# A change to a kernel

A Trainium2 kernel in raw Bass. Each change is traced through the code before it is run; then its result is given, and at the end why.

## The inputs

From the reference program:

~~~python
kernel_name = 'mk_adj_seq_d1_adj_r2_2829be'
_drawn_inputs = setup_inputs
def setup_inputs(seed: int=0):
    np.random.seed(seed)
    _w = jnp.asarray
    def _rec_inputs():
        import jax
        import jax.numpy as jnp
        _gk = jax.random.key(seed)
        x = 7.22e-05 + 1 * jax.random.normal(jax.random.fold_in(_gk, 1), (8, 1024, 256), jnp.float32)
        _a = jax.random.bernoulli(jax.random.fold_in(_gk, 2), 0.00390625, (8, 1024, 1024))
        adj = _a.astype(jnp.int32)
        return (x, adj)
    x, adj = _rec_inputs()
    def _L0_gnn_setup():
        import jax, jax.numpy as jnp
        import numpy as np
        B, N, E, FF, L = (8, 1024, 256, 128, 2)
        LN_EPS = 1e-05
        SCALE = float(np.sqrt(FF))
        def layer_norm(x, g, b):
            m = jnp.mean(x, axis=-1, keepdims=True)
            v = jnp.mean(jnp.square(x - m), axis=-1, keepdims=True)
            return (x - m) * jax.lax.rsqrt(v + LN_EPS) * g + b
        key = jax.random.key(seed)
        ks = jax.random.split(key, 9)
        s = 0.02
        node_fts = jax.random.normal(ks[0], (B, N, E), jnp.float32)
        rel_edges = jax.random.randint(ks[1], (B, N, N), 0, 2, jnp.int32)
        Wq = jax.random.normal(ks[2], (L, FF, E), jnp.float32) * s
        bq = jnp.zeros((L, FF), jnp.float32)
        Wk = jax.random.normal(ks[3], (L, FF, E), jnp.float32) * s
        bk = jnp.zeros((L, FF), jnp.float32)
        Wc = jax.random.normal(ks[4], (L, E, E), jnp.float32) * s
        ln_g = jnp.ones((L, E), jnp.float32)
        ln_b = jnp.zeros((L, E), jnp.float32)
        return {'node_fts': node_fts, 'rel_edges': rel_edges, 'Wq': Wq, 'bq': bq, 'Wk': Wk, 'bk': bk, 'Wc': Wc, 'ln_g': ln_g, 'ln_b': ln_b}
    _L0_gnn_all = _L0_gnn_setup()
    _L0_gnn_in = {k: v for k, v in _L0_gnn_all.items() if k in ('Wq', 'bq', 'Wk', 'bk', 'Wc', 'ln_g', 'ln_b')}
    del _L0_gnn_all
    return {'x': x, 'adj': adj, 'L0_gnn_Wq': _L0_gnn_in['Wq'], 'L0_gnn_bq': _L0_gnn_in['bq'], 'L0_gnn_Wk': _L0_gnn_in['Wk'], 'L0_gnn_bk': _L0_gnn_in['bk'], 'L0_gnn_Wc': _L0_gnn_in['Wc'], 'L0_gnn_ln_g': _L0_gnn_in['ln_g'], 'L0_gnn_ln_b': _L0_gnn_in['ln_b']}
def setup_inputs(seed=0):
    import zlib
    import numpy as np
    out = dict(_drawn_inputs(seed))
    spreads = {'L0_gnn_bq': (0.0, 0.8),
     'L0_gnn_bk': (0.0, 0.8),
     'L0_gnn_ln_g': (1.0, 0.2),
     'L0_gnn_ln_b': (0.0, 0.1)}
    factors = {'L0_gnn_Wq': 2.953, 'L0_gnn_Wk': 2.811}
    for name, (base, spread) in spreads.items():
        noise = np.random.default_rng([zlib.crc32(name.encode()), seed]).standard_normal(out[name].shape)
        drawn = base * np.exp(spread * noise) if base else spread * noise
        out[name] = jnp.asarray(drawn.astype(out[name].dtype))
    for name, factor in factors.items():
        out[name] = (out[name] * factor).astype(out[name].dtype)
    return out
~~~

## The kernel

This version passes the check below.

~~~python
import concourse.bass as bass
from concourse import mybir
from contextlib import ExitStack
def gnn_kernel(nc, x, adj, wq, bq, wk, bk, wc, ln_g, ln_b, out):
    fp32 = mybir.dt.float32
    fp32r = mybir.dt.float32r
    bf16 = mybir.dt.bfloat16
    fp16 = mybir.dt.float16
    int32 = mybir.dt.int32
    ALU = mybir.AluOpType
    ACT = mybir.ActivationFunctionType
    AX = mybir.AxisListType
    P = 128
    NG, N, D = x.shape
    L, F, _ = wq.shape
    TILES = N // P
    DT = D // P
    PAIRS = NG // 2
    HALF = N // 2
    BANK = 512
    STAGES = 2 * L
    STEPS = STAGES * TILES
    EPS = 1e-5
    PENALTY = -1e30
    SCALE = float(F) ** 0.5
    NO_EDGE = -PENALTY / SCALE / 2
    SCHEDULE = [[("z", 2, 0), ("xT", 0, 1)], [("z", 3, 0), ("xT", 1, 1)], [("q", 0, 1)], [("k", 0, 1), ("xT", 2, 1)],
                [("z", 0, 1)], [("z", 1, 1), ("xT", 3, 1)], [("k", 1, 1)], [("q", 1, 1)]]
    AHEAD = [("wqk", 0), ("xT", 0), ("xT", 1), ("xT", 2), ("xT", 3), ("q", 0), ("k", 0), ("k", 1), ("wc", 0),
             ("q", 1)]
    FIRST_Q = AHEAD.index(("q", 0))
    BEHIND = [("wqk", 1), ("wc", 1), ("z", 0), ("z", 1)]
    FIRST_GROUPS = len(AHEAD + BEHIND)
    WIDE = FIRST_GROUPS + len(SCHEDULE[0])
    GROUPS = sum(map(len, SCHEDULE))
    WARM_UP = 7
    ADJ_RING = 4
    FIRST_ADJ = 8
    RING = 4
    LAG = 3
    UP = 2.0 ** 15
    EXPONENT = 0x7F800000
    ONE_BIT = 2.0 ** 23
    SMALLEST = 2.0 ** -90
    NORM_REACH = float(D) ** 0.5
    x_v = x.rearrange("g (j a p) d -> g j p a d", p=P, a=2)
    out_v = out.rearrange("g (j a p) d -> g j p a d", p=P, a=2)
    adj_v = adj.rearrange("g (t p) i -> g t p i", p=P)
    ctx = ExitStack()
    with ctx:
        def sb(name, shape, dt=fp32):
            return ctx.enter_context(nc.sbuf_tensor(name, shape, dt))
        def pb(name, shape):
            return ctx.enter_context(nc.psum_tensor(name, shape, fp32))
        def sem(name):
            return ctx.enter_context(nc.semaphore(name))
        def split(name, shape):
            return sb(name + "_high", shape, fp32r), sb(name + "_low", shape, fp32r)
        ident = sb("ident", [P, P])
        bq_sb = sb("bq_sb", [P, L])
        bk_sb = sb("bk_sb", [P, L])
        gain = sb("gain", [P, L, D])
        shift = sb("shift", [P, L, D])
        minus_half = sb("minus_half", [P, 1])
        eps = sb("eps", [P, 1])
        table_loaded = sb("table_loaded", [P, 1])
        wqk = [split(f"wqk{k}", [P, 2, DT * F]) for k in range(L)]
        wcT = [split(f"wcT{k}", [P, DT, D]) for k in range(L)]
        nodes = [sb(f"nodes{s}", [P, TILES, D]) for s in range(4)]
        penalty = [sb(f"penalty{s}", [P, TILES, N], bf16) for s in range(2)]
        adj_in = sb("adj_in", [P, ADJ_RING, N], int32)
        spare = [nodes[2 + h][:, :, :].rearrange("p t d -> p (t d)").bitcast(int32) for h in range(2)]
        adj_slot = [adj_in[:, r, :] for r in range(ADJ_RING)] + \
            [spare[h][:, N * i:N * (i + 1)] for h in range(2) for i in range(2)]
        xT = split("xT", [P, DT, N])
        q = [split(f"q{s}", [P, N]) for s in range(2)]
        k = [split(f"k{s}", [P, N]) for s in range(2)]
        z = [sb(f"z{s}", [P, TILES, 2, D], fp16) for s in range(2)]
        masked_scores = sb("masked_scores", [P, N])
        halves16 = [sb(f"halves16_{s}", [P, 2, N], fp16) for s in range(2)]
        landing = [sb(f"landing{s}", [P, N]) for s in range(RING)]
        halvesT = [landing[s][:, :].bitcast(fp16).rearrange("p (c o) -> p c o", o=P) for s in range(RING)]
        wqk_in = landing[0][:, :].rearrange("p (l m d) -> p l m d", l=L, m=2)
        wc_in = landing[1][:, :].rearrange("p (l a d) -> p l a d", l=L, a=DT)
        peaks = sb("peaks", [P, 2, TILES // 2])
        peaks16 = sb("peaks16", [P, (1 + L) * P], bf16)
        spread16 = sb("spread16", [P, 1 + L, P], bf16)
        sums = sb("sums", [P, L])
        top = sb("top", [P, 1 + L])
        later_top = sb("later_top", [P, 3])
        bound = sb("bound", [P, NG + 1])
        exponent = sb("exponent", [P, NG + 1], int32)
        z_up = sb("z_up", [P, NG + 1])
        z_down = sb("z_down", [P, NG + 1])
        neg_max = sb("neg_max", [P, RING])
        row_sum = sb("row_sum", [P, RING])
        inverse = sb("inverse", [P, RING])
        has_edge = sb("has_edge", [P, RING])
        weight = sb("weight", [P, RING])
        y = sb("y", [P, RING, D])
        stats = sb("stats", [P, RING, 6])
        moments = sb("moments", [P, RING, 2])
        var_eps = sb("var_eps", [P, 1])
        rstd = sb("rstd", [P, 1])
        last_var_eps = sb("last_var_eps", [P, 2])
        last_rstd = sb("last_rstd", [P, 2])
        normed = sb("normed", [P, D])
        centred = sb("centred", [P, D])
        scores_ps = pb("scores_ps", [P, N])
        probs_ps = pb("probs_ps", [P, N])
        ctx_ps = [pb(f"ctx_ps{s}", [P, BANK]) for s in range(2)]
        proj_ps = [pb(f"proj_ps{s}", [P, BANK]) for s in range(2)]
        wqk_arrived = [sem(f"wqk_arrived{k}") for k in range(L)]
        wc_arrived = sem("wc_arrived")
        biases_in = sem("biases_in")
        vectors_in = sem("vectors_in")
        constants = sem("constants")
        x_in = [[sem(f"x_in{s}{j}") for j in range(TILES // 2)] for s in range(4)]
        stored = [[sem(f"stored{s}{j}") for j in range(TILES // 2)] for s in range(4)]
        adj_arrived = [sem(f"adj_arrived{r}") for r in range(FIRST_ADJ)]
        penalties = sem("penalties")
        early_penalties = sem("early_penalties")
        proj_made = sem("proj_made")
        proj_high = sem("proj_high")
        proj_split = sem("proj_split")
        scores_made = sem("scores_made")
        masked = sem("masked")
        probs_made = sem("probs_made")
        highs16_made = sem("highs16_made")
        lows16_made = sem("lows16_made")
        transposed = [sem(f"transposed{r}") for r in range(RING)]
        peaks_made = sem("peaks_made")
        sums_made = sem("sums_made")
        sums_laid = sem("sums_laid")
        peaks_laid = sem("peaks_laid")
        spread = sem("spread")
        tops_made = sem("tops_made")
        later_tops = sem("later_tops")
        scale_step = sem("scale_step")
        scaled = sem("scaled")
        ctx_made = sem("ctx_made")
        inverted = sem("inverted")
        weighted = sem("weighted")
        y_made = sem("y_made")
        stats_made = sem("stats_made")
        moments_made = sem("moments_made")
        norm_step = sem("norm_step")
        last_var_made = sem("last_var_made")
        last_rstd_made = sem("last_rstd_made")
        last_norm_step = sem("last_norm_step")
        last_tiles_made = sem("last_tiles_made")
        nodes_made = sem("nodes_made")
        block = ctx.enter_context(nc.Block())
        def dest(kind, j, s, part):
            if kind == "wqk":
                return wqk[j][part][:, :, :]
            if kind == "wc":
                return wcT[j][part][:, :, :]
            if kind == "xT":
                return xT[part][:, :, 2 * P * j:2 * P * (j + 1)]
            if kind == "z":
                return z[s % 2][:, 2 * j:2 * j + 2, part, :]
            return {"q": q, "k": k}[kind][s % 2][part][:, HALF * j:HALF * (j + 1)]
        def node_set(p, s):
            return (p + s // STAGES) % 2 * 2 + s % 2
        def scale_of(p, s):
            return 2 * (p + s // STAGES) + s % 2 if s % STAGES < 2 else NG
        def scaled_at(i):
            return {0: 2, NG: 4}.get(i, 2 * (i + 2))
        def peaks_in(p, last, g):
            s, t = g // TILES, g % TILES
            if p == 0 and g < 2:
                return [(0, 1, 2 * t + i) for i in range(2)]
            if s == 2 and not last:
                return [(p + 1, t % 2, t // 2)]
            return []
        def laid_in(p, last, g):
            return [2 * of + side for of, side, j in peaks_in(p, last, g) if j == TILES // 2 - 1]
        EARLY = TILES
        def make_penalty(engine, wait_ge, p, n, made):
            if n < 2 * TILES:
                r, loads = n % FIRST_ADJ, n // FIRST_ADJ + 1
            else:
                r, loads = n % ADJ_RING, 2 + 4 * p + (n - 2 * TILES) // ADJ_RING + 1
            wait_ge(adj_arrived[r], 16 * loads)
            engine.tensor_scalar(penalty[n // TILES % 2][:, n % TILES, :], adj_slot[r], 0.0, PENALTY,
                                 ALU.is_equal, ALU.mult).then_inc(made, 1)
        def bank(n):
            return (proj_ps + ctx_ps)[n % 4] if n < WIDE else proj_ps[n % 2]
        def bank_free(n):
            return n - 3 if n < WIDE else n - 1
        def bank_as(n, kind):
            ps = bank(n)[:, :]
            return ps if kind in ("q", "k") else ps.rearrange("p (a c) -> p a c", a=2)
        PAIR_GROUPS = STAGES * GROUPS
        def stage_groups(last, s):
            return [(kind, j, s + on) for step in SCHEDULE for kind, j, on in step
                    if not (last and s + on >= STAGES)]
        def groups_of(last, g):
            s, t = g // TILES, g % TILES
            made = stage_groups(last, s)
            first = [(kind, j, 0, len(AHEAD) + i) for i, (kind, j) in enumerate(BEHIND)] if g == 0 else []
            return first + [(kind, j, s + on, FIRST_GROUPS + s * GROUPS + made.index((kind, j, s + on)))
                            for kind, j, on in SCHEDULE[t] if (kind, j, s + on) in made]
        AHEAD_GROUPS = [(kind, j, 0, i) for i, (kind, j) in enumerate(AHEAD)]
        def split_with(last, kind, j, s):
            if s == 0 and (kind, j) in AHEAD + BEHIND:
                return (AHEAD + BEHIND).index((kind, j)) + 1
            made_in = s if (kind, j, 0) in [group for step in SCHEDULE for group in step] else s - 1
            return FIRST_GROUPS + made_in * GROUPS + stage_groups(last, made_in).index((kind, j, s)) + 1
        FIRST = range(TILES)
        BODY = range(TILES, STEPS + TILES)
        def exists(p, last, u):
            return u >= 0 and not (last and u >= STEPS)
        @block.sync
        def _(sp):
            def load_adj(graph, t, r):
                sp.dma_start(adj_slot[r], adj_v[graph, t]).then_inc(adj_arrived[r], 16)
            def load_x(p, side, j):
                into = node_set(p, side)
                sp.dma_start(nodes[into][:, 2 * j:2 * j + 2, :], x_v[2 * p + side, j]).then_inc(x_in[into][j], 16)
            def spread_peaks(graph, rows):
                sp.wait_ge(peaks_laid, graph + 1)
                if graph > 0:
                    sp.wait_ge(tops_made, graph)
                sp.dma_start_transpose(spread16[:, 0:rows, :], peaks16[:, 0:rows * P]).then_inc(spread, 16)
            def transpose(p, v):
                sp.wait_ge(lows16_made, p * STEPS + (v + 1))
                if v >= RING:
                    sp.wait_ge(ctx_made, p * STEPS + (v - RING + 1))
                sp.dma_start_transpose(halvesT[v % RING],
                                       halves16[v % 2][:, :, :].rearrange("p a i -> p (a i)")
                                       ).then_inc(transposed[v % RING], 16)
            def step(p, last, g):
                s, t = g // TILES, g % TILES
                pair = [(side, (g - TILES * (2 + side) - 7) // 2) for side in range(2)
                        if (g - TILES * (2 + side) - 7) % 2 == 0
                        and 0 <= g - TILES * (2 + side) - 7 < TILES]
                for side, j in pair:
                    if last and side == 1 and j == TILES // 2 - 1:
                        sp.wait_ge(last_tiles_made, 2)
                    else:
                        sp.wait_ge(nodes_made, p * STEPS + (TILES * (2 + side) + 2 * j + 2))
                    made = node_set(p, side)
                    sp.dma_start(out_v[p * 2 + side, j],
                                 nodes[made][:, 2 * j:2 * j + 2, :]).then_inc(stored[made][j], 16)
                if exists(p, last, g - 1):
                    transpose(p, g - 1)
                for graph in laid_in(p, last, g - 1):
                    spread_peaks(graph, 1)
                if s == 1 and not last and t >= TILES // 2:
                    for side in range(2):
                        if p > 0:
                            sp.wait_ge(stored[node_set(p + 1, side)][t - TILES // 2], 16 * ((p + 1) // 2))
                        load_x(p + 1, side, t - TILES // 2)
                if s == 4 and not last and t < ADJ_RING:
                    sp.wait_ge(penalties, p * 16 + (24 + t + 1 - EARLY))
                    load_adj(p * 2 + 3, ADJ_RING + t, t)
                if s == 1 and not last and t < ADJ_RING:
                    sp.wait_ge(penalties, p * 16 + (16 - EARLY))
                    sp.wait_ge(early_penalties, EARLY)
                    load_adj(p * 2 + 2, t, t)
                if s == 3 and not last:
                    sp.wait_ge(penalties, p * 16 + (16 + t + 1 - EARLY))
                    load_adj(p * 2 + (2 if t < ADJ_RING else 3), (ADJ_RING + t) % TILES, t % ADJ_RING)
            def load_wqk(layer):
                for m, w in enumerate((wq, wk)):
                    sp.dma_start(wqk_in[:, layer, m, :], w[layer]).then_inc(wqk_arrived[layer], 16)
            load_wqk(0)
            for j in range(TILES // 2):
                load_x(0, 0, j)
            for layer in range(L):
                sp.dma_start(wc_in[:, layer], wc[layer].rearrange("(a p) d -> p a d", p=P)).then_inc(wc_arrived, 16)
            for t in range(ADJ_RING):
                load_adj(0, t, t)
            for layer in range(1, L):
                load_wqk(layer)
            for j in range(TILES // 2):
                load_x(0, 1, j)
            for t in range(ADJ_RING, FIRST_ADJ):
                load_adj(0, t, t)
            sp.wait_ge(sums_laid, L)
            spread_peaks(0, 1 + L)
            for g in FIRST:
                for n in range(2 * g - 2, 2 * g):
                    if 0 <= n < FIRST_ADJ:
                        sp.wait_ge((early_penalties, penalties)[n % 2], n // 2 + 1)
                        load_adj(1, n, n)
                step(0, False, g)
            for p in range(PAIRS):
                for g in BODY:
                    step(p, p == PAIRS - 1, g)
            for made in range(4):
                for j in range(TILES // 2):
                    sp.wait_ge(stored[made][j], 16 * PAIRS // 2)
        @block.gpsimd
        def _(pool):
            nc.gpsimd.memset(ident[:, :], 0.0).then_inc(constants, 1)
            pool.wait_ge(constants, 1)
            nc.gpsimd.affine_select(out=ident[:, :], in_=ident[:, :], compare_op=ALU.not_equal, fill=1.0,
                                    base=0, pattern=[[-1, P]], channel_multiplier=1).then_inc(constants, 1)
            nc.gpsimd.memset(minus_half[:, :], -0.5).then_inc(constants, 1)
            nc.gpsimd.memset(eps[:, :], EPS).then_inc(constants, 1)
            with nc.allow_non_contiguous_dma(reason="a few bias values, once"):
                for b_sb, b in ((bq_sb, bq), (bk_sb, bk)):
                    pool.dma_start(b_sb[:, :], b.rearrange("l f -> f l")).then_inc(biases_in, 16)
            for n in range(0, 2 * TILES, 2):
                make_penalty(nc.gpsimd, pool.wait_ge, 0, n, early_penalties)
                if n == 0:
                    for v_sb, v in ((gain, ln_g), (shift, ln_b)):
                        pool.dma_start(v_sb[:, :, :], v[None, :, :].to_broadcast([P, L, D])).then_inc(vectors_in, 16)
            pool.wait_ge(vectors_in, 32)
            pool.wait_ge(constants, 4)
            def norm(p, u):
                s, t = u // TILES, u % TILES
                layer, r = s // 2, u % RING
                done = p * (STEPS * 5) + 5 * u
                pool.wait_ge(moments_made, p * STEPS + (u + 1))
                nc.gpsimd.tensor_tensor(var_eps[:, :], moments[:, r, 1:2], eps[:, :],
                                        ALU.add).then_inc(norm_step, 1)
                pool.wait_ge(norm_step, done + 1)
                nc.gpsimd.tensor_tensor(rstd[:, :], var_eps[:, :], minus_half[:, :],
                                        ALU.pow).then_inc(norm_step, 1)
                nc.gpsimd.tensor_tensor(centred[:, :], y[:, r, :], moments[:, r, 0:1].to_broadcast([P, D]),
                                        ALU.subtract).then_inc(norm_step, 1)
                pool.wait_ge(norm_step, done + 3)
                nc.gpsimd.tensor_tensor(normed[:, :], centred[:, :], rstd[:, :].to_broadcast([P, D]),
                                        ALU.mult).then_inc(norm_step, 1)
                pool.wait_ge(norm_step, done + 4)
                nc.gpsimd.tensor_tensor(centred[:, :], normed[:, :], gain[:, layer, :],
                                        ALU.mult).then_inc(norm_step, 1)
                pool.wait_ge(norm_step, done + 5)
                nc.gpsimd.tensor_tensor(nodes[node_set(p, s)][:, t, :], centred[:, :], shift[:, layer, :],
                                        ALU.add).then_inc(nodes_made, 1)
            for p in range(PAIRS - 1):
                for u in range(STEPS):
                    norm(p, u)
            for u in range(STEPS - 2):
                norm(PAIRS - 1, u)
            for i in range(2):
                u = STEPS - 2 + i
                pool.wait_ge(moments_made, (PAIRS - 1) * STEPS + u + 1)
                nc.gpsimd.tensor_tensor(last_var_eps[:, i:i + 1], moments[:, u % RING, 1:2], eps[:, :],
                                        ALU.add).then_inc(last_var_made, 1)
                pool.wait_ge(last_var_made, i + 1)
                nc.gpsimd.tensor_tensor(last_rstd[:, i:i + 1], last_var_eps[:, i:i + 1], minus_half[:, :],
                                        ALU.pow).then_inc(last_rstd_made, 1)
        @block.scalar
        def _(act):
            act.wait_ge(constants, 2)
            nc.scalar.activation(table_loaded[:, :], ident[:, 0:1], ACT.Exp)
            def projections(p, groups):
                for kind, j, s, n in groups:
                    act.wait_ge(proj_made, p * PAIR_GROUPS + (n + 1))
                    bias = {"q": bq_sb, "k": bk_sb}.get(kind)
                    layer = s // 2 % L
                    if kind == "z":
                        i = scale_of(p, s)
                        act.wait_ge(scaled, scaled_at(i))
                        nc.scalar.activation(dest(kind, j, s, 0), bank_as(n, kind), ACT.Identity,
                                             scale=z_up[:, i:i + 1]).then_inc(proj_high, 1)
                        continue
                    nc.scalar.activation(dest(kind, j, s, 0), bank_as(n, kind), ACT.Identity,
                                         bias=0.0 if bias is None else bias[:, layer:layer + 1],
                                         ).then_inc(proj_high, 1)
            def step(p, last, g):
                if exists(p, last, g):
                    r = g % RING
                    act.wait_ge(masked, p * STEPS + (g + 1))
                    if g > 0:
                        act.wait_ge(lows16_made, p * STEPS + g)
                    nc.scalar.activation(probs_ps[:, :], masked_scores[:, :], ACT.Exp,
                                         bias=neg_max[:, r:r + 1], scale=-1.0,
                                         accum_out=row_sum[:, r:r + 1]).then_inc(probs_made, 1)
                projections(p, groups_of(last, g))
                if exists(p, last, g):
                    act.wait_ge(probs_made, p * STEPS + (g + 1))
                    if g >= 2:
                        act.wait_ge(transposed[(g - 2) % RING], 16 * ((p * STEPS + g - 2) // RING + 1))
                    nc.scalar.activation(halves16[g % 2][:, 0, :], probs_ps[:, :], ACT.Identity,
                                         scale=UP).then_inc(highs16_made, 1)
            projections(0, AHEAD_GROUPS[:FIRST_Q])
            act.wait_ge(biases_in, 32)
            projections(0, AHEAD_GROUPS[FIRST_Q:])
            for g in FIRST:
                step(0, False, g)
            for p in range(PAIRS):
                for g in BODY:
                    step(p, p == PAIRS - 1, g)
        @block.vector
        def _(dve):
            def projections(p, groups):
                for kind, j, s, n in groups:
                    dve.wait_ge(proj_high, p * PAIR_GROUPS + (n + 1))
                    high, low = dest(kind, j, s, 0), dest(kind, j, s, 1)
                    if kind == "z":
                        i = scale_of(p, s)
                        dve.wait_ge(scaled, scaled_at(i))
                        nc.vector.scalar_tensor_tensor(out=low, in0=bank_as(n, kind), scalar=z_up[:, i:i + 1],
                                                       in1=high, op0=ALU.mult, op1=ALU.subtract).then_inc(proj_split, 1)
                        continue
                    high = high.bitcast(fp32)
                    if kind in ("q", "k"):
                        bias, layer = {"q": bq_sb, "k": bk_sb}[kind], s // 2 % L
                        nc.vector.scalar_tensor_tensor(out=low, in0=bank_as(n, kind), scalar=bias[:, layer:layer + 1],
                                                       in1=high, op0=ALU.add, op1=ALU.subtract).then_inc(proj_split, 1)
                    else:
                        nc.vector.tensor_tensor(low, bank_as(n, kind), high, ALU.subtract).then_inc(proj_split, 1)
            def chunk_peak(p, side, j):
                held = node_set(p, side)
                dve.wait_ge(x_in[held][j], 16 * (p // 2 + 1))
                if p > 0:
                    dve.wait_ge(tops_made, 2 * (p - 1) + side + 1)
                nc.vector.tensor_reduce(out=peaks[:, side, j:j + 1],
                                        in_=nodes[held][:, 2 * j:2 * j + 2, :].rearrange("p a d -> p (a d)"),
                                        axis=AX.X, op=ALU.max, apply_absolute_value=True).then_inc(peaks_made, 1)
            def lay_peaks(graph):
                side = graph % 2
                dve.wait_ge(peaks_made, 4 * graph + 4 if graph < 2 else 8 * (graph // 2) + 7 + side)
                if graph > 0:
                    dve.wait_ge(spread, 16 * graph)
                nc.vector.tensor_copy(peaks16[:, 0:P].rearrange("p (j r) -> p j r", j=TILES // 2),
                                      peaks[:, side, :, None].to_broadcast([P, TILES // 2, 2 * P // TILES])
                                      ).then_inc(peaks_laid, 1)
            def scale(i, reach, layer, nth):
                nc.vector.tensor_scalar(bound[:, i:i + 1], reach, top[:, 1 + layer:2 + layer], SMALLEST,
                                        ALU.mult, ALU.max).then_inc(scale_step, 1)
                dve.wait_ge(scale_step, 2 * nth + 1)
                nc.vector.tensor_single_scalar(exponent[:, i:i + 1], bound[:, i:i + 1].bitcast(int32), EXPONENT,
                                               ALU.bitwise_and).then_inc(scale_step, 1)
                dve.wait_ge(scale_step, 2 * nth + 2)
                nc.vector.tensor_scalar(z_up[:, i:i + 1].bitcast(int32), exponent[:, i:i + 1], -1.0, 268 * ONE_BIT,
                                        ALU.mult, ALU.add).then_inc(scaled, 1)
                nc.vector.tensor_scalar(z_down[:, i:i + 1].bitcast(int32), exponent[:, i:i + 1], 1.0, -29 * ONE_BIT,
                                        ALU.mult, ALU.add).then_inc(scaled, 1)
            def layer_scale():
                dve.wait_ge(vectors_in, 32)
                for at, v_sb in ((0, gain), (1, shift)):
                    nc.vector.tensor_reduce(out=later_top[:, at:at + 1], in_=v_sb[:, 0, :], axis=AX.X, op=ALU.max,
                                            apply_absolute_value=True).then_inc(later_tops, 1)
                dve.wait_ge(later_tops, 2)
                nc.vector.tensor_scalar(later_top[:, 2:3], later_top[:, 0:1], NORM_REACH, later_top[:, 1:2],
                                        ALU.mult, ALU.add).then_inc(later_tops, 1)
                dve.wait_ge(later_tops, 3)
                scale(NG, later_top[:, 2:3], 1, 1)
            def graph_scale(graph):
                dve.wait_ge(spread, 16 * (graph + 1))
                nc.vector.tensor_reduce(out=bound[:, graph:graph + 1], in_=spread16[:, 0, :], axis=AX.X,
                                        op=ALU.max).then_inc(tops_made, 1)
                dve.wait_ge(tops_made, graph + 1)
                scale(graph, bound[:, graph:graph + 1], 0, graph + 1)
            def step(p, last, g):
                s, t = g // TILES, g % TILES
                u, v = g - LAG - 1, g - 2
                if exists(p, last, g):
                    if s == 0:
                        dve.wait_ge((early_penalties, penalties)[t % 2], t // 2 + 1)
                    elif t == 0 and s % STAGES < 2:
                        if s == 1:
                            dve.wait_ge(early_penalties, EARLY)
                        dve.wait_ge(penalties, p * 16 + (16 * (s // STAGES) + 8 * (s % STAGES + 1) - EARLY))
                    if g > 0:
                        dve.wait_ge(probs_made, p * STEPS + g)
                    dve.wait_ge(scores_made, p * STEPS + (g + 1))
                    r = g % RING
                    nc.vector.tensor_tensor_reduce(out=masked_scores[:, :], in0=scores_ps[:, :],
                                                   in1=penalty[s % 2][:, t, :], scale=-1.0 / SCALE, scalar=3e38,
                                                   op0=ALU.add, op1=ALU.min,
                                                   accum_out=neg_max[:, r:r + 1]).then_inc(masked, 1)
                if exists(p, last, v):
                    r = v % RING
                    dve.wait_ge(probs_made, p * STEPS + (v + 1))
                    nc.vector.reciprocal(inverse[:, r:r + 1], row_sum[:, r:r + 1]).then_inc(inverted, 1)
                    i = scale_of(p, v // TILES)
                    dve.wait_ge(scaled, scaled_at(i))
                    nc.vector.tensor_scalar(has_edge[:, r:r + 1], neg_max[:, r:r + 1], NO_EDGE, z_down[:, i:i + 1],
                                            ALU.is_lt, ALU.mult).then_inc(inverted, 1)
                if exists(p, last, u):
                    r = u % RING
                    dve.wait_ge(ctx_made, p * STEPS + (u + 1))
                    dve.wait_ge(weighted, p * STEPS + (u + 1))
                    if u >= RING:
                        dve.wait_ge(nodes_made, p * STEPS + (u - RING + 1))
                    nc.vector.scalar_tensor_tensor(out=y[:, r, :], in0=ctx_ps[u % 2][:, 0:D],
                                                   scalar=weight[:, r:r + 1],
                                                   in1=nodes[node_set(p, u // TILES)][:, u % TILES, :],
                                                   op0=ALU.mult, op1=ALU.add).then_inc(y_made, 1)
                if exists(p, last, v):
                    r = v % RING
                    dve.wait_ge(inverted, 2 * (p * STEPS + v) + 2)
                    nc.vector.tensor_tensor(weight[:, r:r + 1], inverse[:, r:r + 1], has_edge[:, r:r + 1],
                                            ALU.mult).then_inc(weighted, 1)
                if exists(p, last, u):
                    r = u % RING
                    dve.wait_ge(y_made, p * STEPS + (u + 1))
                    nc.vector.bn_stats(stats[:, r, :], y[:, r, :]).then_inc(stats_made, 1)
                if p == 0 and g == 0:
                    dve.wait_ge(spread, 16)
                    nc.vector.tensor_reduce(out=top[:, :], in_=spread16[:, :, :], axis=AX.X,
                                            op=ALU.max).then_inc(tops_made, 1)
                    dve.wait_ge(tops_made, 1)
                    scale(0, top[:, 0:1], 0, 0)
                if s == 0:
                    make_penalty(nc.vector, dve.wait_ge, p, 2 * t + 1, penalties)
                if s in (3, 4) and not last:
                    make_penalty(nc.vector, dve.wait_ge, p, 2 * TILES + TILES * (s - 3) + t, penalties)
                if exists(p, last, u):
                    r = u % RING
                    dve.wait_ge(stats_made, p * STEPS + (u + 1))
                    nc.vector.bn_aggr(moments[:, r, :], stats[:, r, :]).then_inc(moments_made, 1)
                for of, side, j in peaks_in(p, last, g):
                    chunk_peak(of, side, j)
                for graph in laid_in(p, last, g):
                    lay_peaks(graph)
                if p == 0 and g == 2:
                    layer_scale()
                for graph in laid_in(p, last, g - 3):
                    graph_scale(graph)
                projections(p, groups_of(last, g))
                if exists(p, last, g):
                    dve.wait_ge(highs16_made, p * STEPS + (g + 1))
                    nc.vector.scalar_tensor_tensor(out=halves16[g % 2][:, 1, :], in0=probs_ps[:, :], scalar=UP,
                                                   in1=halves16[g % 2][:, 0, :],
                                                   op0=ALU.mult, op1=ALU.subtract).then_inc(lows16_made, 1)
            for group in AHEAD_GROUPS[:FIRST_Q]:
                projections(0, [group])
                if group[0] == "xT":
                    chunk_peak(0, 0, group[1])
            lay_peaks(0)
            dve.wait_ge(wc_arrived, 16 * L)
            nc.vector.tensor_reduce(out=sums[:, :], in_=wc_in, axis=AX.XY, op=ALU.add,
                                    apply_absolute_value=True).then_inc(sums_made, 1)
            dve.wait_ge(sums_made, 1)
            for layer in range(L):
                nc.vector.tensor_copy(peaks16[:, (1 + layer) * P:(2 + layer) * P],
                                      sums[:, layer:layer + 1].to_broadcast([P, P])).then_inc(sums_laid, 1)
            dve.wait_ge(biases_in, 32)
            projections(0, AHEAD_GROUPS[FIRST_Q:])
            for g in FIRST:
                step(0, False, g)
            for p in range(PAIRS):
                for g in BODY:
                    step(p, p == PAIRS - 1, g)
            for i in range(2):
                r, t = (STEPS - 2 + i) % RING, TILES - 2 + i
                dve.wait_ge(last_rstd_made, i + 1)
                nc.vector.tensor_scalar(y[:, r, :], y[:, r, :], moments[:, r, 0:1], last_rstd[:, i:i + 1],
                                        ALU.subtract, ALU.mult).then_inc(last_norm_step, 1)
                dve.wait_ge(vectors_in, 32)
                dve.wait_ge(last_norm_step, 2 * i + 1)
                nc.vector.tensor_tensor(y[:, r, :], y[:, r, :], gain[:, L - 1, :],
                                        ALU.mult).then_inc(last_norm_step, 1)
                dve.wait_ge(last_norm_step, 2 * i + 2)
                nc.vector.tensor_tensor(nodes[node_set(PAIRS - 1, 1)][:, t, :], y[:, r, :], shift[:, L - 1, :],
                                        ALU.add).then_inc(last_tiles_made, 1)
        @block.tensor
        def _(pe):
            def product(ps, terms):
                for i, (a, b) in enumerate(terms):
                    last = nc.tensor.matmul(ps, a, b, start=i == 0, stop=i == len(terms) - 1)
                return last
            def three(high_low_a, high_low_b):
                (ah, al), (bh, bl) = high_low_a, high_low_b
                return [(ah, bh), (ah, bl), (al, bh)]
            def projection(p, last, kind, j, s, n):
                layer = s // 2 % L
                free = bank_free(n)
                if kind in ("q", "k"):
                    free = max(free, split_with(last, "xT", 2 * j + 1, s))
                if kind == "z":
                    free = max(free, split_with(last, "xT", j, s))
                if s == 0 and kind in ("q", "z"):
                    free = max(free, split_with(last, "wqk" if kind == "q" else "wc", 0, 0))
                if free > 0:
                    pe.wait_ge(proj_split, p * PAIR_GROUPS + free)
                if kind in ("wqk", "wc"):
                    if kind == "wqk":
                        pe.wait_ge(wqk_arrived[j], 32)
                    else:
                        pe.wait_ge(wc_arrived, 16 * L)
                    for a in range(2):
                        for d in range(DT):
                            src = wqk_in[:, j, a, d * P:(d + 1) * P] if kind == "wqk" else \
                                wc_in[:, j, a, d * P:(d + 1) * P]
                            at = (a * DT + d) * P if kind == "wqk" else d * D + a * P
                            done = nc.tensor.transpose(bank(n)[:, at:at + P], src, ident[:, :])
                elif kind == "xT":
                    held = node_set(p, s)
                    if layer == 0:
                        pe.wait_ge(x_in[held][j], 16 * ((p + s // STAGES) // 2 + 1))
                    else:
                        pe.wait_ge(nodes_made, p * STEPS + (TILES * (s - 2) + 2 * j + 2))
                    for a in range(2):
                        for d in range(DT):
                            done = nc.tensor.transpose(bank_as(n, kind)[:, d, a * P:(a + 1) * P],
                                                       nodes[held][:, 2 * j + a, d * P:(d + 1) * P], ident[:, :])
                elif kind == "z":
                    high_low_w = wcT[layer]
                    for a in range(2):
                        c = (2 * j + a) * P
                        done = product(bank(n)[:, a * D:(a + 1) * D],
                                       [pair for d in range(DT)
                                        for pair in three([part[:, d, c:c + P] for part in xT],
                                                          [part[:, d, :] for part in high_low_w])])
                else:
                    m = 0 if kind == "q" else 1
                    done = product(bank(n)[:, :],
                                   [pair for d in range(DT)
                                    for pair in three([part[:, m, d * F:(d + 1) * F] for part in wqk[layer]],
                                                      [part[:, d, HALF * j:HALF * (j + 1)] for part in xT])])
                done.then_inc(proj_made, 1)
            def step(p, last, g):
                s, t = g // TILES, g % TILES
                side = s % 2
                if exists(p, last, g):
                    if t == 0:
                        pe.wait_ge(proj_split, p * PAIR_GROUPS + max(split_with(last, "k", 1, s),
                                                                     split_with(last, "q", 0, s)))
                    if t == TILES // 2:
                        pe.wait_ge(proj_split, p * PAIR_GROUPS + split_with(last, "q", 1, s))
                    if g > 0:
                        pe.wait_ge(masked, p * STEPS + g)
                    rows = slice(t * P, (t + 1) * P)
                    (qh, ql), (kh, kl) = q[side], k[side]
                    halves = [(scores_ps[:, HALF * h:HALF * (h + 1)], slice(HALF * h, HALF * (h + 1)))
                              for h in range(2)]
                    for ps, cols in halves:
                        nc.tensor.matmul(ps, qh[:, rows], kh[:, cols], start=True, stop=False)
                        nc.tensor.matmul(ps, qh[:, rows], kl[:, cols], start=False, stop=False)
                    for ps, cols in halves:
                        done = nc.tensor.matmul(ps, ql[:, rows], kh[:, cols], start=False, stop=True)
                    done.then_inc(scores_made, 1)
                for group in groups_of(last, g):
                    projection(p, last, *group)
                u = g - LAG
                if exists(p, last, u):
                    if u % TILES == 0:
                        pe.wait_ge(proj_split, p * PAIR_GROUPS + split_with(last, "z", 3, u // TILES))
                    if u >= 2:
                        pe.wait_ge(y_made, p * STEPS + (u - 1))
                    zz, ps = z[u // TILES % 2], ctx_ps[u % 2][:, 0:D]
                    pe.wait_ge(transposed[u % RING], 16 * ((p * STEPS + u) // RING + 1))
                    for i in range(TILES):
                        high, low = halvesT[u % RING][:, i, :], halvesT[u % RING][:, TILES + i, :]
                        nc.tensor.matmul(ps, high, zz[:, i, 0, :], start=i == 0, stop=False)
                        nc.tensor.matmul(ps, high, zz[:, i, 1, :], start=False, stop=False)
                        done = nc.tensor.matmul(ps, low, zz[:, i, 0, :], start=False, stop=i == TILES - 1)
                    done.then_inc(ctx_made, 1)
            pe.wait_ge(constants, 2)
            for _ in range(WARM_UP):
                nc.tensor.matmul(scores_ps[:, 0:P], ident[:, :], ident[:, :], start=True, stop=True)
            for group in AHEAD_GROUPS:
                projection(0, False, *group)
            for g in FIRST:
                step(0, False, g)
            for p in range(PAIRS):
                for g in BODY:
                    step(p, p == PAIRS - 1, g)
_INS = ['x', 'adj', 'L0_gnn_Wq', 'L0_gnn_bq', 'L0_gnn_Wk', 'L0_gnn_bk', 'L0_gnn_Wc', 'L0_gnn_ln_g', 'L0_gnn_ln_b']
def kernel(**inputs):
    import numpy as _np
    import concourse.bacc as _bacc
    from concourse import mybir as _mybir
    from concourse.bass_utils import run_bass_kernel_spmd as _run
    nc = _bacc.Bacc("TRN2", target_bir_lowering=False, num_devices=1)
    arrays, args = {}, []
    for name in _INS:
        a = _np.ascontiguousarray(inputs[name])
        arrays[f"in_{name}"] = a
        args.append(nc.dram_tensor(f"in_{name}", a.shape, _mybir.dt.from_np(a.dtype), kind="ExternalInput").ap())
    args.append(nc.dram_tensor("out_0", inputs["x"].shape, _mybir.dt.float32, kind="ExternalOutput").ap())
    gnn_kernel(nc, *args)
    r = _run(nc, [arrays], core_ids=[0])
    return r.results[0]["out_0"]
~~~

## The check

Each version is built for the chip and then run in the instruction-level simulator with its race detector on. The run must end, and the outputs must be finite and agree with the reference within bounds. A version can fail by a data race, a semaphore race, a deadlock, NaN or inf, wrong values, a read of memory that it has not written, or a refusal by the build. The simulator fills memory that was never written with NaN and refuses most reads of bytes that still belong to an earlier tile.

## Change 1, to the kernel above

~~~diff
--- before.py
+++ after.py
@@ -226,6 +226,8 @@
                 sp.dma_start_transpose(spread16[:, 0:rows, :], peaks16[:, 0:rows * P]).then_inc(spread, 16)
             def transpose(p, v):
                 sp.wait_ge(lows16_made, p * STEPS + (v + 1))
+                if p == 0 and v < L:
+                    sp.wait_ge(proj_made, FIRST_GROUPS)
                 if v >= RING:
                     sp.wait_ge(ctx_made, p * STEPS + (v - RING + 1))
                 sp.dma_start_transpose(halvesT[v % RING],
@@ -372,13 +374,13 @@
                     nc.scalar.activation(probs_ps[:, :], masked_scores[:, :], ACT.Exp,
                                          bias=neg_max[:, r:r + 1], scale=-1.0,
                                          accum_out=row_sum[:, r:r + 1]).then_inc(probs_made, 1)
-                projections(p, groups_of(last, g))
                 if exists(p, last, g):
                     act.wait_ge(probs_made, p * STEPS + (g + 1))
                     if g >= 2:
                         act.wait_ge(transposed[(g - 2) % RING], 16 * ((p * STEPS + g - 2) // RING + 1))
                     nc.scalar.activation(halves16[g % 2][:, 0, :], probs_ps[:, :], ACT.Identity,
                                          scale=UP).then_inc(highs16_made, 1)
+                projections(p, groups_of(last, g))
             projections(0, AHEAD_GROUPS[:FIRST_Q])
             act.wait_ge(biases_in, 32)
             projections(0, AHEAD_GROUPS[FIRST_Q:])
@@ -467,6 +469,10 @@
                                                    in1=penalty[s % 2][:, t, :], scale=-1.0 / SCALE, scalar=3e38,
                                                    op0=ALU.add, op1=ALU.min,
                                                    accum_out=neg_max[:, r:r + 1]).then_inc(masked, 1)
+                if g == TILES and p > 0:
+                    projections(p - 1, groups_of(False, STEPS + TILES - 1))
+                elif g > 1 or p > 0:
+                    projections(p, groups_of(last, g - 1))
                 if exists(p, last, v):
                     r = v % RING
                     dve.wait_ge(probs_made, p * STEPS + (v + 1))
@@ -516,7 +522,8 @@
                     layer_scale()
                 for graph in laid_in(p, last, g - 3):
                     graph_scale(graph)
-                projections(p, groups_of(last, g))
+                if p == 0 and g == 0:
+                    projections(p, groups_of(last, g))
                 if exists(p, last, g):
                     dve.wait_ge(highs16_made, p * STEPS + (g + 1))
                     nc.vector.scalar_tensor_tensor(out=halves16[g % 2][:, 1, :], in0=probs_ps[:, :], scalar=UP,
@@ -630,8 +637,6 @@
                     for ps, cols in halves:
                         done = nc.tensor.matmul(ps, ql[:, rows], kh[:, cols], start=False, stop=True)
                     done.then_inc(scores_made, 1)
-                for group in groups_of(last, g):
-                    projection(p, last, *group)
                 u = g - LAG
                 if exists(p, last, u):
                     if u % TILES == 0:
@@ -646,6 +651,8 @@
                         nc.tensor.matmul(ps, high, zz[:, i, 1, :], start=False, stop=False)
                         done = nc.tensor.matmul(ps, low, zz[:, i, 0, :], start=False, stop=i == TILES - 1)
                     done.then_inc(ctx_made, 1)
+                for group in groups_of(last, g):
+                    projection(p, last, *group)
             pe.wait_ge(constants, 2)
             for _ in range(WARM_UP):
                 nc.tensor.matmul(scores_ps[:, 0:P], ident[:, :], ident[:, :], start=True, stop=True)
~~~

### Trace

1. Hunks, in order.
 - SP `transpose`: for p=0, v=0 and 1, adds `sp.wait_ge(proj_made, FIRST_GROUPS)`. Touches landing[0] and landing[1].
 - ACT `step`: `projections` moves below the `halves16` high write.
 - DVE `step`: projections of step g-1 now run after `masked` of g. At g=8 with p>0 they are taken from `(p-1, 39)`.
 - DVE: the old call remains only for p=0, g=0.
 - PE `step`: projection groups move below the ctx product. Touches proj_ps, ctx_ps, xT, q, k, z, proj_split.

2. Constants: AHEAD has 10 groups and BEHIND 4, so FIRST_GROUPS=14 and WIDE=16. GROUPS=12, PAIR_GROUPS=48, STEPS=32, PAIRS=4.

3. SP wait. landing[0] holds `wqk_in` and landing[1] holds `wc_in`; their last PE readers are n=10 and n=11. `proj_made` has only PE as incrementer, and 14 covers both. Can it hang? Transpose v=0 runs in SP step 1, while PE makes 10..15 in step 0 without needing `transposed`: u=-3 does not exist. The DVE read of `wc_in` into `sums` precedes lows16 and is covered by the sums_made wait. No cycle arises here.

4. Is every group split once and in order? For p=0, DVE step 0 splits n=10..15. At g=1, `g > 1 or p > 0` is false, so nothing repeats. g=2 takes step 1 (n=16, 17) and g=8 takes step 7. g=9..39 take 8..38. At p=1, g=8 the call is `projections(0, groups_of(False, 39))`: s=4, t=7, n=14+48+11=73, so it waits `proj_high` for 74. Step 9 then takes (1, groups of 8), n=26 plus 48, which is 74, the next one. For the last pair, g=39 would be left over, but `s + on >= STAGES` empties it; z3 of stage 3, made at g=25, is split at g=26. The sequence has no gap.

5. PSUM banks. n=14 and 15 lie in ctx_ps[0] and [1], split at DVE step 0. PE ctx for u=0 comes in step 3 and waits split of z3 (n=16), count 17, so both banks are free. From n=16, `bank_free` n-1 means groups through n-2 are split, n-2 being the previous user of that proj_ps bank. PE step 1 first group needs 15, second 16: DVE step 0 supplies 16.

6. Could the one-step delay deadlock? A middle trip, g=11 (k0, xT2): PE issues scores(11), ctx(8), then k0. ctx(8) needs transposed of 8, from lows16 of DVE step 8, and z3 of stage 1 (made at g=9, split in DVE step 10). The second group, xT2, needs step 10's q0 split, which DVE does after masked(11); that needs scores(11), already issued by PE. DVE's wait there is proj_high of step 10; ACT makes it after highs(10), which needs only transposed(8). DVE lows(11) needs highs(11), now before ACT's projections(11). Each edge points backwards.

7. Consumers of late splits. k1 (t=6) is split at t=7 after masked, and PE waits for it at t=0. q1 (t=7) is split at the next t=0, with PE's scores waiting for it only at `t == TILES // 2`; earlier rows use the first half of q. For q0 at t=2, xT1 from t=1 is split at DVE t=2 after masked. k1 at t=6 uses xT3 from t=5, likewise. z2 and z3 use xT2 and xT3 split earlier.

8. Overwrites. Does late xT low damage an older reader? xT2 of the next stage is made at t=3, after z2 at t=0 on PE. The Trainium skill's page on TensorE states that matmuls start and complete in program order, so `proj_made` for xT2 covers that read. z0 of the next stage, made at t=4, fills the buffer whose last ctx was PE step t=2, earlier in the same queue. q and k alternate by stage.

9. Scales and nodes. z0 for s=1 at g=4 waits scaled 6. DVE gives it in `graph_scale(1)` at step 4, after only step 3's splits (k0, xT2), which need no scale. Step 28 uses graph 2, scaled at step 25. xT3 of stage 2 at PE step 13 needs nodes_made 8; y(7) is at DVE step 11. xT0 of stage 3 at step 16 needs 10; y(9) is at step 13. These close with steps to spare.

10. ACT reorder: highs16 writes `halves16[g % 2]` after transposed g-2, and exp(g+1) still waits lows16 g+1, so probs_ps keeps its reader. ACT and DVE reads of one projection bank remain ordered by `proj_high`. Moved instructions keep their operands and engines.

11. Weighing: no fault was met. The riskiest access is the first ctx write into ctx_ps[0], formerly a projection bank, closed by `split_with(last, "z", 3, u // TILES)`. The pair hand-over is closed by `projections(p - 1, groups_of(False, STEPS + TILES - 1))`. The forecast is that the version will pass.

Verdict before the run: it passes the check (chance of passing: 88 in 100).

### Result

The version passed the check. It also gave the right result on a Trainium2 chip.

## Why change 1 passed

A near version deadlocked:

~~~text
DeadlockException: Deadlock detected!
simulate(): machine quiescent with 35 timeline(s) still parked — deadlock:
  core 0 I-2189: parked on SemWait { wait: SyncWait { sync_type: semaphore, id: 148, ant_name: Some("proj_made"), wait_mode: sem_ge_imm, wait_value: Some(15), wait_reg: None }, receive_overhead_ns: 4 }
  core 0 I-3436: parked on SemWait { wait: SyncWait { sync_type: semaphore, id: 151, ant_name: Some("scores_made"), wait_mode: sem_ge_imm, wait_value: Some(2), wait_reg: None }, receive_overhead_ns: 7 }
[cut]
~~~

From that version to this one:

~~~diff
--- before.py
+++ after.py
@@ -472,5 +472,5 @@
                 if g == TILES and p > 0:
                     projections(p - 1, groups_of(False, STEPS + TILES - 1))
-                elif g > 0:
+                elif g > 1 or p > 0:
                     projections(p, groups_of(last, g - 1))
                 if exists(p, last, v):
@@ -523,4 +523,6 @@
                 for graph in laid_in(p, last, g - 3):
                     graph_scale(graph)
+                if p == 0 and g == 0:
+                    projections(p, groups_of(last, g))
                 if exists(p, last, g):
                     dve.wait_ge(highs16_made, p * STEPS + (g + 1))
~~~

The easiest break was pair 0's start. PE step 0 makes groups 10 to 15, and only 0 to 9 were split beforehand. `bank_free` returns `n - 3` while `n < WIDE`, so groups 10 to 13 need at most 10 splits. Group 14 needs `proj_split` at 11, that is, group 10 split. DVE must therefore split within step 0, and `if p == 0 and g == 0:` before `projections(p, groups_of(last, g))` does that. DVE reaches it without scores of step 1.

The near version lacked that call and used `elif g > 0:`, so groups 10 to 15 were split in step 1, after `masked` of step 1. That needs `scores_made` at 2, which PE issues only after step 0's groups. The message fits: one wait is for `proj_made` at 15 (likely ACT, for group 14) and one for `scores_made` at 2 (likely DVE). PE's own wait lies in the cut part, so its value comes from the code. `elif g > 1 or p > 0:` keeps step 1 from splitting the same groups again. The rule comes from the code: an in-order queue must not wait for a split that depends on its own later instruction. The chip result is a separate run.

The trace in hindsight. The forecast was right, but the startup cycle was closed only indirectly: step 4 has DVE step 0 split 10 to 15, while no step says PE's group 14 needs 11 splits before scores of step 1. Step 5: "n-2 being the previous user of that proj_ps bank", said from n=16, is false for 16 and 17. Their banks were last used by 12 and 13, since 14 and 15 lie in `ctx_ps`; the wait is still sufficient. Step 6: highs(10) "needs only transposed(8)" omits `probs_made` at 11, which comes from ACT's own earlier exp. The result settles the middle-trip and pair hand-over doubts for these runs.

To carry over. When a consumer's drain is deferred by one step past a wait on the producer's next output, count the first trip's free-buffer waits: here the last two of six groups in one step, 14 and 15, needed splits from that same step.
